# A change to a kernel

A Trainium2 kernel in raw Bass. Each change is traced through the code before it is run; then its result is given, and at the end why.

## The inputs

From the reference program:

~~~python
kernel_name = 'mk_seq_preln_d2_jaxref_r4_53f6dd'
~~~

The reference program's inputs, by name, type and shape:

~~~text
L0_attn_x: float32 [4, 1024, 256]
L0_attn_ln_w: float32 [256]
L0_attn_ln_b: float32 [256]
L0_attn_Wi: float32 [64, 256]
L0_attn_bi: float32 [64]
L0_attn_Wf: float32 [64, 256]
L0_attn_bf: float32 [64]
L0_attn_Wz: float32 [64, 256]
L0_attn_bz: float32 [64]
L0_attn_Wo: float32 [64, 256]
L0_attn_bo: float32 [64]
L0_attn_Wp: float32 [256, 64]
L0_attn_bp: float32 [256]
L0_ffn_w12: float32 [8, 1024, 256]
L0_ffn_w3: float32 [8, 256, 512]
L0_ffn_gate_w: float32 [8, 256]
L1_attn_Q: float32 [64, 256, 16]
L1_attn_K: float32 [64, 256, 16]
L1_attn_V: float32 [64, 256, 16]
L1_attn_W: float32 [256, 64, 16]
L1_ffn_gate_w: bfloat16 [32, 256]
L1_ffn_bias: float32 [32]
L1_ffn_W1: bfloat16 [32, 256, 128]
L1_ffn_W3: bfloat16 [32, 256, 128]
L1_ffn_W2: bfloat16 [32, 128, 256]
L1_ffn_sw1: bfloat16 [128, 256]
L1_ffn_sw3: bfloat16 [128, 256]
L1_ffn_sw2: bfloat16 [256, 128]
~~~

## The kernel

This version passes the check below. Parts that the changes do not touch are left out, as marked.

~~~python
from contextlib import ExitStack
import concourse.bass as bass
from concourse import mybir
F32 = mybir.dt.float32
F32R = mybir.dt.float32r
BF16 = mybir.dt.bfloat16
I32 = mybir.dt.int32
U32 = mybir.dt.uint32
ALU = mybir.AluOpType
ACT = mybir.ActivationFunctionType
AX_X = mybir.AxisListType.X
P = 128
EPS = 1e-5
BIG = -1e30
class Steps:
    def __init__(self, eng, sem):
        self.eng, self.sem, self.base, self.n, self.i, self.per = eng, sem, 0, 0, None, 0
# ... lines 18 to 25 left out
    def done(self, ins):
        ins.then_inc(self.sem, 1)
        self.n += 1
    def sync(self):
        at = self.base + self.n
        self.eng.wait_ge(self.sem, at if self.i is None else self.i * self.per + at)
def network(nc, x_in, a_params, w12T, w3T, gate0T, wqkT, wvT, woT, swT, bias1, W1, W3, W2, out):
    B, S, D = x_in.shape
    T = B * S
# ... lines 35 to 39 left out
    NH, DQ = wqkT.shape[2], wqkT.shape[3] // 2
    N = (a_params.shape[1] - 3 * D - 4 - 2 * KD) // (4 * KD)
# ... lines 42 to 45 left out
    GT = G * P
# ... lines 47 to 52 left out
    NPAIR = NH // 2
    QT = S // P
    NC2 = S // 512
# ... lines 56 to 59 left out
    TOK, GATE = D, D + 1
    FIRST, GAP, SECOND = D + 1, D + 2, D + 3
    routed0 = nc.dram_tensor("routed0", (E0 * REGION, D + 4), F32).ap()
# ... lines 63 to 68 stand in the diff
            return ctx.enter_context(nc.sbuf_tensor(name, shape, dt))
        def sem(name):
            return ctx.enter_context(nc.semaphore(name))
        X = sb("X", [P, NT, D])
        ident = sb("ident", [P, P])
        ones = sb("ones", [P, P])
        tri = sb("tri", [P, P], BF16)
        onesb = sb("onesb", [P, P], BF16)
        identb = sb("identb", [P, P], BF16)
# ... lines 78 to 93 left out
        def place(name, shape, dt=F32):
            n = 2 if dt == BF16 else 4
            for s in shape[1:]:
                n *= s
            t = nc.alloc_sbuf_tensor_at(name, shape, dt, offset=at[0])
            at[0] += (n + 31) // 32 * 32
            assert at[0] <= arena_at + 4 * arena_size, (name, at[0] - arena_at - 4 * arena_size)
            return t
        PS = ctx.enter_context(nc.psum_tensor("PS", [P, 8, 512], F32))
# ... lines 103 to 173 left out
        BLOCKS = [(c, j) for c in range(NC2) for j in range(4 * (c + 1))]
        CHUNKS = [(t, c) for t in range(QT) for c in range(t // 4 + 1)]
        ROUND = 3
        ROUNDS = len(BLOCKS) // ROUND
        WIDTH = [512 - max(0, j * P - c * 512) for c, j in BLOCKS]
        P_SPLIT = max(sum(WIDTH[r * ROUND:(r + 1) * ROUND]) for r in range(0, ROUNDS, 2))
        P_SIZE = P_SPLIT + max(sum(WIDTH[r * ROUND:(r + 1) * ROUND]) for r in range(1, ROUNDS, 2))
        P_AT = [P_SPLIT * (m // ROUND % 2) + sum(WIDTH[m // ROUND * ROUND:m]) for m in range(len(BLOCKS))]
        ST_BANK = (4, 5, 1)
# ... lines 183 to 193 stand in the diff
        c_k1 = [place(f"c_k1_{h}", [P, S], F32R) for h in range(2)]
        c_q2 = [place(f"c_q2_{h}", [P, S], F32R) for h in range(2)]
        c_k2 = [place(f"c_k2_{h}", [P, S], F32R) for h in range(2)]
# ... lines 197 to 199 left out
        c_v = place("c_v", [P, QT, NH * DQ])
        c_vh = [place(f"c_vh_{h}", [P, QT, DQ]) for h in range(2)]
# ... lines 202 to 208 stand in the diff
        at[0] = after_tiles
        c_wqkf = place("c_wqkf", [P, KD, NH, P])
# ... lines 211 to 260 left out
        s_pass = sem("wait_passed")
# ... lines 262 to 304 left out
        s_cwo = sem("c_output_weights_loaded")
# ... lines 306 to 320 left out
        s_cmT = sem("c_max_transposed")
        s_cm = sem("c_max_rows_ready")
        s_cT = sem("c_scoresT_ready")
        s_cP = sem("c_probs_ready")
        s_cPu = sem("c_probs_multiplied")
# ... lines 326 to 332 stand in the diff
        s_dax = sem("d_sums_started")
        s_dgt = sem("d_expert_gates_taken")
# ... lines 335 to 392 left out
        def all_rstds(dve, st, t=0, n=NT):
# ... lines 394 to 397 left out
        def apply_norm(dve, t, rows, xn_ready):
            for q in range(G):
                dve.tensor_scalar(rows[:, q, :], tile_of(t, q), means[:, bass.ds(t + q, 1)], rstds[:, bass.ds(t + q, 1)],
                                  ALU.subtract, ALU.mult).then_inc(xn_ready, 1)
        def transpose_group(pe, bank, rows):
            for k in range(KD):
                for q in range(G):
                    ins = pe.transpose(PS[:, bank + k, q * P:(q + 1) * P], rows[:, q, k * P:(k + 1) * P], ident[:, :])
            return ins
# ... lines 407 to 414 stand in the diff
                table[name] = (r, at[r] + 1)
                at[r] += 1
            return table
# ... lines 418 to 444 stand in the diff
        @block.sync
        def _(sp):
# ... lines 447 to 455 left out
            for g in range(NG):
                sp.wait_ge(s_x1, (g + 1) * G)
                sp.dma_start(acc0[g * GT:(g + 1) * GT, :].rearrange("(q p) d -> p q d", p=P), X[:, g * G:(g + 1) * G, :]).then_inc(s_xs, 16)
            sp.dma_start(acc0[T:T + P, :], zeros[:, :]).then_inc(s_xs, 16)
# ... lines 460 to 462 left out
            with sp.Fori(0, E1) as r:
                sp.dma_start(routed1[bass.ds(r * C1, C1), :].rearrange("(a p) d -> p a d", p=P), b_empty[:, :, :]).then_inc(s_dz, 16)
            with sp.Fori(0, NT + C1 // P) as r:
                sp.dma_start(acc[1][bass.ds(r * P, P), :], zeros[:, :]).then_inc(s_dax, 16)
# ... lines 467 to 469 left out
            sp.sem_inc(s_pass, 1)
            for e in range(E0):
                row = sp.value_load(b_zrowi[0:1, e:e + 1], min_val=0, max_val=E0 * REGION - P)
                sp.dma_start(routed0[bass.ds(row, P), :], b_tail[:, :]).then_inc(s_bzero, 16)
# ... lines 474 to 477 left out
            with sp.Fori(0, TILES0 // 2) as i:
                for j in range(2):
# ... lines 480 to 482 left out
                    sp.dma_start(b_xt[:, j, :], routed0[bass.ds(row, P), :]).then_inc(s_bin[j], 16)
            sp.wait_ge(s_dz, 16 * E1)
            finish_stage(sp, 2)
            def stage_weights(head, h):
                for n in range(2):
# ... lines 488 to 498 stand in the diff
                    if last < NH:
                        sp.wait_ge(s_cPu, H * len(BLOCKS) + 2 * ROUND)
                        stage_v(hp * 2 + (h + 1), 1 - h)
# ... lines 502 to 531 stand in the diff
            for h in range(2):
                sp.wait_ge(s_cw[h], B * NPAIR * 32)
            sp.dma_start(d_swb[:, :], swT).then_inc(s_dl, 16)
            sp.dma_start(d_bias[:, 0, :], bias1.rearrange("(a e) -> a e", a=1).broadcast_to([P, E1])).then_inc(s_dl, 16)
            finish_stage(sp, 3)
            def load_weights(e, q):
                sp.wait_ge(s_dec, e + 1)
                sp.wait_ge(s_dec2, e + 1)
                for n, w in enumerate((W1, W3)):
                    sp.dma_start(d_wb[:, q, n * D:(n + 1) * D].rearrange("p (k i) -> p k i", k=KD),
                                 w[bass.ds(e, 1), :, :].rearrange("e (k p) i -> p (e k) i", p=P)).then_inc(s_dw[q], 16)
                sp.dma_start(d_wb[:, q, 2 * D:3 * D], W2[bass.ds(e, 1), :, :].rearrange("e i d -> i (e d)")).then_inc(s_dw[q], 16)
            def load_rows(e, q):
                sp.wait_ge(s_det, e + 1)
                sp.wait_ge(s_dgt, e * 2 + 2)
                sp.dma_start(d_xe[:, q, :, :], routed1[bass.ds(e * C1, C1), :].rearrange("(a p) d -> p a d", p=P)).then_inc(s_dxe[q], 16)
            for q in range(EBUF):
                load_weights(q, q)
            with sp.Fori(0, NG) as g:
                sp.wait_ge(s_dsa, g * (G // 2) + (G // 2 + 1))
                sp.dma_start(acc[0][bass.ds(g * GT, GT), :].rearrange("(q p) d -> p q d", p=P), X[:, bass.ds(g * G, G), :]).then_inc(s_dax, 16)
# ... lines 553 to 569 left out
        def _(pool):
# ... lines 571 to 611 left out
            pool.sem_inc(s_pass, 1)
            pool.dma_start(c_wqkf[:, :, :, :], wqkT).then_inc(s_cl, 16)
            pool.dma_start(c_wvf[:, :, :], wvT).then_inc(s_cl, 16)
            def add_rows(n, r):
# ... lines 616 to 619 left out
                pool.sem_inc(s_pass, 1)
# ... lines 621 to 624 left out
            with pool.Fori(0, TILES0 // BY - 1) as i:
                for r in range(BY):
                    add_rows(i * BY + (r + BY), r)
# ... lines 628 to 634 stand in the diff
                                       base=0, pattern=[[1, P]], channel_multiplier=-1))
            st.sync()
            pool.sem_inc(s_cset, 1)
            def copy_k(H, h):
                pool.wait_ge(s_cqs, H * 6 + 6)
                pool.sem_inc(s_pass, 1)
                pool.tensor_copy(c_k2[h][0:DQ, :], c_k1[h][0:DQ, :].bitcast(F32)).then_inc(s_ck2, 1)
            def head_adds(b, hp, h, nxt):
                H = b * NH + hp * 2 + h
                final = isinstance(hp, int) and hp == NPAIR - 1
                for m, (c, j) in enumerate(BLOCKS):
                    off = max(0, j * P - c * 512)
                    pool.wait_ge(s_cP, H * len(BLOCKS) + (m + 1 + ROUND))
                    done, p = H * len(BLOCKS) + (m + 2 * ROUND), c_p[:, P_AT[m]:P_AT[m] + WIDTH[m]]
                    if j == 0:
                        pool.wait_ge(s_cD, H * NC2 + (c + 1))
                        pool.sem_inc(s_pass, 1)
                        if c == 0:
                            pool.tensor_copy(c_den[c][:, :], p).then_inc(s_cPa, 1)
                    elif j == 1 and c > 0:
                        pool.sem_inc(s_pass, 1)
                        pool.tensor_tensor(c_den[c][:, :], c_p[:, P_AT[m - 1]:P_AT[m - 1] + WIDTH[m - 1]], p, ALU.add).then_inc(s_cPa, 2)
# ... lines 657 to 720 left out
        def _(act):
# ... lines 722 to 729 left out
            with act.Fori(0, B // 2) as p:
# ... lines 731 to 736 left out
                for g in range(4):
                    act.wait_ge(s_agate, p * 4 + (g + 1))
                    dst = (a_lf, a_li, a_z, a_o)[g]
                    fn = (ACT.Identity, ACT.Identity, ACT.Tanh, ACT.Tanh)[g]
                    src = PS[:, 2 * (g % 2):2 * (g % 2) + 2, :].rearrange("p a n -> p (a n)")
                    act.activation(dst[:, :], src, fn, bias=a_hbo[:, 0:1] if g == 3 else a_bias[:, g:g + 1],
                                   scale=0.5 if g == 3 else 1.0).then_inc(s_agev, 1)
# ... lines 744 to 775 left out
            def take_y(n, r):
                act.wait_ge(s_by, n + 1)
                act.wait_ge(s_btk, n + 3)
                if not (isinstance(n, int) and n < BY):
                    act.wait_ge(s_bst, n * 16 - 16 * (BY - 1))
                act.sem_inc(s_pass, 1)
                act.activation(b_y[:, r, :], PS[:, 6 + r % 2, 0:D], ACT.Identity, bias=zeros[:, 0:1],
                               scale=b_wt[:, r:r + 1]).then_inc(s_bye, 1)
# ... lines 784 to 803 left out
            with act.Fori(0, NPAIR) as hp:
                act.activation(c_wqk[0][:, :, bass.ds(hp * 2, 2), :], c_wqkf[:, :, bass.ds(hp * 2, 2), :], ACT.Copy).then_inc(s_cwh, 1)
                act.activation(c_wv[0][:, :, bass.ds(hp * P, P)], c_wvf[:, :, bass.ds(hp * P, P)], ACT.Copy).then_inc(s_cwh, 1)
            act.wait_ge(s_cwl, 2 * NPAIR)
# ... lines 808 to 812 left out
            def take_xT(batch, g):
                for k in range(KD):
                    act.wait_ge(s_ctp, batch * (KD * S // GT) + (g * KD + k + 1))
                    act.activation(c_xT[0][:, k, g * GT:(g + 1) * GT], PS[:, 2 + k, :], ACT.Copy).then_inc(s_cxh, 1)
            def take_v(batch, a, table):
                for t in range(QT):
                    act.wait_ge(s_cv, batch * (2 * QT) + (a * QT + t + 1))
                    act.activation(c_v[:, t, a * 512:(a + 1) * 512], PS[:, 2 + t % 2, :], ACT.Copy).then_inc(s_turn[t % 2], 1)
                for n in (QT - 2, QT - 1):
                    r, turn = table[f"V{a * QT + n}"]
                    act.wait_ge(s_turn[r], turn + 1)
                act.sem_inc(s_cve, 1)
            def take_max(H):
# ... lines 826 to 832 stand in the diff
                dst, src = ((c_q1[h][DQ:P, cols], PS[0:DQ, 0, :]), (c_q1[h][0:DQ, cols], PS[0:DQ, 0, :]),
                            (c_k1[h][0:DQ, cols], PS[DQ:P, 0, :]))[part]
                act.activation(dst, src, ACT.Copy).then_inc(s_cqs, 1)
            def probabilities(H, m):
                skip = P if WIDTH[m] == P else 0
                act.wait_ge(s_cT, H * len(BLOCKS) + (m + 1))
                act.wait_ge(s_cPu, H * len(BLOCKS) + (m // ROUND * ROUND + ROUND))
# ... lines 840 to 881 stand in the diff
            for g in range(S // GT):
                take_xT(0, g)
            for a in range(2):
                take_v(0, a, first_turns())
# ... lines 886 to 897 left out
            def router_tanhs(g, j):
                act.wait_ge(s_dtp, g + 1)
                act.activation(d_xT[j][:, :, :].rearrange("p k t -> p (k t)"),
                               PS[:, 6:8, :].rearrange("p a n -> p (a n)"), ACT.Copy).then_inc(s_dxT, 1)
                act.wait_ge(s_dsc, g + 1)
                act.activation(d_th[j][:, :, :].rearrange("p g e -> p (g e)"), PS[:, j, 0:G * E1], ACT.Tanh, scale=0.5).then_inc(s_dth, 1)
# ... lines 904 to 923 left out
            def take_y(e, half, q, reused=True):
                act.wait_ge(s_dey, e + (EBUF + 1))
                act.wait_ge(s_dgt, e * 2 + (2 * EBUF + 2))
                if reused:
                    act.wait_ge(s_dyst[q % 2], half * 32 - 32)
                act.sem_inc(s_pass, 1)
                for a in range(C1 // P):
                    act.activation(d_y[:, q % YBUF, a, :], PS[:, 4 + q % 2, a * D:(a + 1) * D], ACT.Identity,
                                   bias=zeros[:, 0:1], scale=d_gate[:, q, a:a + 1]).then_inc(s_dye, 1)
# ... lines 933 to 963 left out
        def _(dve):
# ... lines 965 to 1193 left out
            def make_xn(batch, g):
                if g:
                    dve.wait_ge(s_ctp, batch * (KD * S // GT) + g * KD)
                for q in range(G):
                    t = batch * QT + (g * G + q)
                    dve.tensor_scalar(xn[:, q, :], tile_of(t, 0), means[:, bass.ds(t, 1)], rstds[:, bass.ds(t, 1)],
                                      ALU.subtract, ALU.mult).then_inc(s_cxn, 1)
            def low_xT(batch, g):
                for k in range(KD):
                    dve.wait_ge(s_cxh, batch * (KD * S // GT) + (g * KD + k + 1))
                    dve.tensor_tensor(c_xT[1][:, k, g * GT:(g + 1) * GT], PS[:, 2 + k, :],
                                      c_xT[0][:, k, g * GT:(g + 1) * GT].bitcast(F32), ALU.subtract).then_inc(s_turn[k], 1)
            def split_lo(H, h, c, k):
                cols = slice(c * 512, (c + 1) * 512)
                dst, rows, hi = ((c_q2[h][0:DQ, cols], slice(0, DQ), c_q1[h]), (c_k1[h][DQ:P, cols], slice(DQ, P), c_k1[h]))[k]
                dve.wait_ge(s_cqs, H * 6 + (c * 3 + k + 2))
                dve.tensor_tensor(dst, PS[rows, 0, :], hi[0:DQ, cols].bitcast(F32), ALU.subtract).then_inc(s_cks, 1)
# ... lines 1211 to 1239 stand in the diff
                pair = b * NPAIR + hp
                H = pair * 2 + h
                final = isinstance(hp, int) and hp == NPAIR - 1
# ... lines 1243 to 1281 stand in the diff
                        head_steps(b, hp, h, nxt, first, par)
                pair_steps(0, True, 0)
                with dve.Fori(0, NPAIR // 2 - 1) as i:
                    for n in range(2):
                        pair_steps(i * 2 + (n + 1), False, 1 - n)
# ... lines 1287 to 1294 stand in the diff
                dve.sem_inc(s_pass, 1)
                if nxt:
                    batch_moments(b)
            for g in range(S // GT):
# ... lines 1299 to 1311 left out
            table = first_turns()
# ... lines 1313 to 1466 left out
        def _(pe):
# ... lines 1468 to 1507 left out
            def count_before(g):
                pe.wait_ge(s_boh, g + 1)
                for q in range(G):
                    dst = PS[:, 1, q * E0:(q + 1) * E0]
# ... lines 1512 to 1578 left out
            last = TILES0 - 1
# ... lines 1580 to 1585 left out
            second_layer(last, 1, expert_of(last))
            finish_stage(pe, 2)
            pe.sem_inc(s_cPu, 2 * ROUND)
            pe.sem_inc(s_cPa, 2 * ROUND)
# ... lines 1590 to 1595 stand in the diff
            def transpose_x(batch, g, table):
                pe.wait_ge(s_cxn, batch * QT + (g + 1) * G)
                for k in range(KD):
                    r, turn = table[f"X{g * KD + k}"]
                    pe.wait_ge(s_turn[r], turn)
# ... lines 1601 to 1603 left out
            def values(batch, a, table):
                for t in range(QT):
                    r, turn = table[f"V{a * QT + t}"]
                    pe.wait_ge(s_turn[r], turn)
# ... lines 1608 to 1624 left out
            def scores(H, h, n, use):
                t, c = CHUNKS[n]
                w = min(512, (t + 1) * P - c * 512)
                if n in (0, 4):
                    pe.wait_ge(s_cks, H * 4 + (4 if n else 2))
# ... lines 1630 to 1639 stand in the diff
                skip = P if WIDTH[m] == P else 0
                q = slice(c * 512 + off - skip, (c + 1) * 512)
                n = WIDTH[m] + skip
                bank = ST_BANK[m % ROUND]
                diagonal = j * P >= c * 512
                if m == 0:
                    pe.wait_ge(s_cm, H * 16 + 16)
                    pe.wait_ge(s_ck2, H + 1)
# ... lines 1648 to 1656 stand in the diff
                if m == 0:
                    pe.wait_ge(s_cvh[h], nth * 16 + 16)
                pe.wait_ge(s_cP, H * len(BLOCKS) + (m + 1 + ROUND))
                for a in range(2):
# ... lines 1661 to 1663 left out
                    first, n = (tiles[0] - t0), len(tiles)
                    if n == 2:
                        at = P_AT[m] + first * P
                        moving = c_p[:, at:at + 3 * P].rearrange("p (n q) -> p n q", n=3)[:, 0:3:2, :]
                        dst = PS[a * DQ:(a + 1) * DQ, 6 + c, 0:256].rearrange("p (n q) -> p n q", n=2)
                    else:
                        moving = c_p[:, P_AT[m] + first * P:P_AT[m] + (first + 1) * P]
                        dst = PS[a * DQ:(a + 1) * DQ, 6 + c, P:2 * P]
                    ins = pe.matmul(dst, c_vh[h][:, j, :], moving, start=(j == 0), stop=(t0 == 2 + a))
# ... lines 1673 to 1696 stand in the diff
                        scores(H + 1, 1 - h, n, table[f"M{n}"])
                def maxima_ahead(*chunks):
                    for n in chunks * more:
                        scores(H + 2, h, n, table[f"N{n}"])
# ... lines 1701 to 1706 stand in the diff
                        if j == 0:
# ... lines 1708 to 1716 stand in the diff
                    transpose_x(b + 1, 0, table)
                    maxima(7, 8)
                else:
# ... lines 1720 to 1733 stand in the diff
                    projections(0, 1, 2)
# ... lines 1735 to 1742 stand in the diff
                        pe.wait_ge(s_turn[r], turn + 1)
                projections(3, 4)
                maxima_ahead(0)
                projections(5)
# ... lines 1747 to 1765 stand in the diff
                        head_products(b, hp, h, nxt, first, par)
                pair_products(0, True, 0)
                with pe.Fori(0, NPAIR // 2 - 1) as i:
                    for n in range(2):
                        pair_products(i * 2 + (n + 1), False, 1 - n)
# ... lines 1771 to 1787 stand in the diff
            for step in range(3):
                project(0, 0, 0, step)
# ... lines 1790 to 1793 left out
                project(0, 0, 0, step)
            for step in range(3):
# ... lines 1796 to 1808 stand in the diff
            pe.wait_ge(s_cks, B * NH * 4)
            pe.wait_ge(s_dcast, 1)
# ... lines 1811 to 1830 left out
            def count_before(g):
                pe.wait_ge(s_doh, g + 1)
                for q in range(G):
                    dst = PS[:, 2, q * E1:(q + 1) * E1]
# ... lines 1835 to 1951 left out
~~~

## The check

Each version is built for the chip and then run in the instruction-level simulator with its race detector on. The run must end, and the outputs must be finite and agree with the reference within bounds. A version can fail by a data race, a semaphore race, a deadlock, NaN or inf, wrong values, a read of memory that it has not written, or a refusal by the build. The simulator fills memory that was never written with NaN and refuses most reads of bytes that still belong to an earlier tile.

## Change 1, to the kernel above

~~~diff
--- before.py
+++ after.py
@@ -63,6 +63,7 @@
     acc0 = nc.dram_tensor("acc0", (T + P, D), F32).ap()
     W_ROW = D + 1 + E1
     routed1 = nc.dram_tensor("routed1", (E1 * C1, W_ROW), F32).ap()
+    rden = nc.dram_tensor("rden", (2, S), F32).ap()
     acc = [nc.dram_tensor(f"acc1_{j}", (T + 2 * P, D), F32).ap() for j in range(2)]
     with ExitStack() as ctx:
         def sb(name, shape, dt=F32):
@@ -183,11 +184,12 @@
         at[0] = arena_at
         c_wqk = [place(f"c_wqk{n}", [P, KD, NH, P], F32R) for n in ("_hi", "_lo")]
         c_wv = [place(f"c_wv{n}", [P, KD, NH * DQ], F32R) for n in ("_hi", "_lo")]
-        c_wo = place("c_wo", [P, NPAIR, D])
+        c_wo = [place(f"c_wo_{n}", [P, D]) for n in range(2)]
         c_xT = [place(f"c_xT{n}", [P, KD, S], F32R) for n in ("_hi", "_lo")]
         c_st = [[place(f"c_st{n}_{h}", [P, KD, P], F32R) for n in ("_hi", "_lo")] for h in range(2)]
         c_maskq = place("c_maskq", [P, 512], BF16)
         c_maskk = place("c_maskk", [P, P], BF16)
+        c_pick = place("c_pick", [P, NC2, 32])
         c_mr = place("c_mr", [QT, P], F32R)
         heads_at = at[0]
         c_q1 = [place(f"c_q1_{h}", [P, S], F32R) for h in range(2)]
@@ -202,7 +204,8 @@
         c_p = place("c_p", [P, P_SIZE])
         c_den = [place(f"c_den_{c}", [P, 512]) for c in range(NC2)]
         c_max = place("c_max", [P, QT])
-        c_rden = place("c_rden", [P, 256])
+        c_rden = [place(f"c_rden_{h}", [P, P]) for h in range(2)]
+        c_rrow = place("c_rrow", [P, S])
         c_yT = [place(f"c_yT_{n}", [P, S]) for n in range(2)]
         at[0] = router_at
         c_wvf = place("c_wvf", [P, KD, NH * DQ])
@@ -326,7 +329,11 @@
         s_cPa = sem("c_probs_added")
         s_cD = sem("c_den_ready")
         s_cr = sem("c_den_inverted")
-        s_cyn = sem("c_y_normalised")
+        s_cyn = sem("c_y_taken")
+        s_cmr = sem("c_max_row_taken")
+        s_crs = sem("c_inverses_stored")
+        s_crl = sem("c_inverses_spread")
+        s_cym = sem("c_y_normalised")
         s_cz = sem("c_z_ready")
         s_turn = [sem(f"c_turn_over{r}") for r in range(2)]
         s_dz = sem("d_rows_emptied")
@@ -407,8 +414,8 @@
         def finish_stage(eng, n):
             eng.drain().then_inc(stage_end, 1)
             eng.wait_ge(stage_end, 5 * n)
-        def turns(r, heads, ahead, pairs, vs, xts):
-            return heads * (len(CHUNKS) // 2 + (1 if r == 0 else 0)) + 2 * ahead + pairs * (QT // 4) + vs * QT + xts * (S // GT)
+        def turns(heads, ahead, zs, vs, xts):
+            return heads * (len(CHUNKS) // 2) + 2 * ahead + zs + vs * QT + xts * (S // GT)
         def turn_table(order, before):
             at, table = list(before), {}
             for name, r in order:
@@ -418,27 +425,28 @@
         def head_turns(b, hp, h, nxt, first):
             final = isinstance(hp, int) and hp == NPAIR - 1
             fetch = nxt and final
-            follows, more, zs = nxt or not (final and h == 1), nxt or not final, h == 0 and not first
-            pair = b * NPAIR + hp
+            follows, more, zs = nxt or not (final and h == 1), nxt or not final, not first
             order = [(f"M{n}", n % 2) for n in (4, 5, 6)] * follows
             order += [(f"X{k}", k) for k in range(KD)] * (fetch and h == 0)
-            order += [(f"M{n}", n % 2) for n in (7, 8, 9, 10, 11)] * follows
+            order += [("M7", 1)] * follows
+            order += [(f"Z{n}", n % 2) for n in (2, 3)] * (zs and h == 1)
+            order += [(f"M{n}", n % 2) for n in (8, 9, 10, 11)] * follows
             order += [(f"X{KD + k}", k) for k in range(KD)] * (fetch and h == 0)
-            order += [("T", 0)] * follows
             order += [(f"N{n}", n % 2) for n in range(4)] * more
-            order += [(f"Z{n}", n % 2) for n in range(QT // 2)] * zs
-            return turn_table(order, [turns(r, heads=pair * 2 + (h + 1), ahead=1 if follows else 0, pairs=pair - 1 if zs else pair,
-                                            vs=b + 1, xts=b + (2 if fetch and h else 1)) for r in range(2)])
+            order += [(f"Z{n}", n % 2) for n in (0, 1)] * (zs and h == 0)
+            return turn_table(order, [turns(heads=(b * NPAIR + hp) * 2 + (h + 1), ahead=1 if follows else 0,
+                                            zs=b * (2 * NPAIR) if first else (b * NPAIR + hp) * 2 + (h - 2),
+                                            vs=b + 1, xts=b + (2 if fetch and h else 1))] * 2)
         def batch_turns(b, nxt):
             order = [(f"V{n}", n % 2) for n in range(QT)] * nxt
             order += [(f"Z{n}", n % 2) for n in range(QT // 2)]
             order += [(f"V{QT + n}", n % 2) for n in range(QT)] * nxt
-            return turn_table(order, [turns(r, heads=b * NH + (NH + 1 if nxt else NH), ahead=1 if nxt else 0, pairs=b * NPAIR + (NPAIR - 1),
-                                            vs=b + 1, xts=b + (2 if nxt else 1)) for r in range(2)])
+            return turn_table(order, [turns(heads=b * NH + (NH + 1 if nxt else NH), ahead=1 if nxt else 0, zs=b * (2 * NPAIR) + (2 * NPAIR - 2),
+                                            vs=b + 1, xts=b + (2 if nxt else 1))] * 2)
         def first_turns():
             order = [(f"X{g * KD + k}", k) for g in range(S // GT) for k in range(KD)]
             order += [(f"V{n}", n % 2) for n in range(2 * QT)]
-            order += [(f"M{n}", n % 2) for n in range(len(CHUNKS))] + [("T", 0)] + [(f"N{n}", n % 2) for n in range(4)]
+            order += [(f"M{n}", n % 2) for n in range(len(CHUNKS))] + [(f"N{n}", n % 2) for n in range(4)]
             return turn_table(order, [0, 0])
         GP = 2 * S // GT
         BW_LOADS = E0 * KD + KH + 1
@@ -488,11 +496,20 @@
                     sp.dma_start(c_st[h][n][:, :, :].bitcast(F32), c_wqk[n][:, :, bass.ds(head, 1), :].rearrange("p k a c -> p k (a c)").bitcast(F32)).then_inc(s_cw[h], 16)
             def stage_v(head, h):
                 sp.dma_start(c_vh[h][:, :, :], c_v[:, :, bass.ds(head * DQ, DQ)]).then_inc(s_cvh[h], 16)
-            def stage_max(h, use):
-                sp.wait_ge(s_turn[use[0]], use[1] + 1)
+            def stage_max(H, h):
+                sp.wait_ge(s_cmr, H + 1)
                 sp.dma_start(c_q2[h][DQ:DQ + 1, :].rearrange("a (t q) -> a t q", t=QT).bitcast(F32),
                              c_mr[:, :].bitcast(F32)).then_inc(s_cm, 16)
-            def head_operands(b, hp, h, nxt, first):
+            def stage_wo(hp, n):
+                sp.dma_start(c_wo[n][:, :], woT[:, bass.ds(hp, 1), :].rearrange("p a d -> p (a d)")).then_inc(s_cwo, 16)
+            def spread_inverses(H, h):
+                sp.wait_ge(s_cr, H + 1)
+                for c in range(NC2):
+                    sp.dma_start(rden[h:h + 1, c * 512:(c + 1) * 512].rearrange("a (g q) -> (a g) q", g=4),
+                                 c_rden[h][c:P:32, :]).then_inc(s_crs, 16)
+                sp.wait_ge(s_crs, H * 32 + 32)
+                sp.dma_start(c_rrow[h * DQ:(h + 1) * DQ, :], rden[h:h + 1, :].broadcast_to([DQ, S])).then_inc(s_crl, 16)
+            def head_operands(b, hp, h, nxt, first, par):
                 H = b * NH + hp * 2 + h
                 last = hp * 2 + h + 1 if isinstance(hp, int) else 0
                 if nxt or last < NH:
@@ -502,30 +519,38 @@
                     if nxt or last + 2 < NH:
                         sp.wait_ge(s_cqk, H * NC2 + 2 * NC2)
                         stage_weights(hp * 2 + (h + 3) if last + 2 < NH else last + 2 - NH, 1 - h)
-                    stage_max(1 - h, head_turns(b, hp, h, nxt, first)["T"])
+                if h == 1 or not first:
+                    spread_inverses(H - 1, 1 - h)
+                if nxt or last < NH:
+                    stage_max(H + 1, 1 - h)
+                if h == 1 and (nxt or last < NH):
+                    sp.wait_ge(s_cz, (b * NPAIR + hp) * (QT // 2) + QT)
+                    stage_wo(hp + 1 if last < NH else 0, 1 - par)
             def batch_operands(b, nxt):
-                def pair_operands(hp, first):
+                def pair_operands(hp, first, par):
                     for h in range(2):
-                        head_operands(b, hp, h, nxt, first)
+                        head_operands(b, hp, h, nxt, first, par)
                 sp.wait_ge(s_cve, b * 2 + 1)
                 stage_v(0, 0)
                 sp.wait_ge(s_cve, b * 2 + 2)
                 sp.sem_inc(s_pass, 1)
-                pair_operands(0, True)
-                with sp.Fori(0, NPAIR - 3) as i:
-                    pair_operands(i + 1, False)
-                for hp in (NPAIR - 2, NPAIR - 1):
-                    pair_operands(hp, False)
+                pair_operands(0, True, 0)
+                with sp.Fori(0, NPAIR // 2 - 2) as i:
+                    for n in range(2):
+                        pair_operands(i * 2 + (n + 1), False, 1 - n)
+                for hp in (NPAIR - 3, NPAIR - 2, NPAIR - 1):
+                    pair_operands(hp, False, hp % 2)
+                spread_inverses(b * NH + (NH - 1), 1)
             sp.wait_ge(s_bst, 16 * TILES0)
             for g in range(NG):
                 sp.dma_start(X[:, g * G:(g + 1) * G, :], acc0[g * GT:(g + 1) * GT, :].rearrange("(q p) d -> p q d", p=P)).then_inc(s_x[g], 16)
-            sp.dma_start(c_wo[:, :, :], woT).then_inc(s_cwo, 16)
+            stage_wo(0, 0)
             sp.wait_ge(s_cwl, 2 * NPAIR)
             for h in range(2):
                 stage_weights(h, h)
             sp.wait_ge(s_cqk, NC2)
             stage_weights(2, 0)
-            stage_max(0, first_turns()["T"])
+            stage_max(0, 0)
             with sp.Fori(0, B - 1) as b:
                 batch_operands(b, True)
             batch_operands(B - 1, False)
@@ -628,7 +653,10 @@
             finish_stage(pool, 2)
             st.done(pool.memset(c_maskq[:, :], 0.0))
             st.done(pool.memset(c_maskk[:, :], 0.0))
-            st.sync()
+            st.done(pool.memset(c_pick[:, :, :], 0.0))
+            st.sync()
+            for c in range(NC2):
+                st.done(pool.memset(c_pick[:, c, :].rearrange("p (n s) -> p n s", s=NC2)[:, :, c], 1.0))
             st.done(pool.affine_select(out=c_maskq[:, 512 - P:512], in_=c_maskq[:, 512 - P:512], compare_op=ALU.is_ge, fill=1.0,
                                        base=0, pattern=[[-1, P]], channel_multiplier=1))
             st.done(pool.affine_select(out=c_maskk[:, :], in_=c_maskk[:, :], compare_op=ALU.is_ge, fill=1.0,
@@ -826,7 +854,15 @@
                 act.wait_ge(s_cmT, H + 1)
                 if not (isinstance(H, int) and H == 0):
                     act.wait_ge(s_cm, H * 16)
-                act.activation(c_mr[:, :], PS[0:QT, 2, 0:P], ACT.Copy, scale=-1.0).then_inc(s_turn[0], 1)
+                act.activation(c_mr[:, :], PS[0:QT, 6, 384:512], ACT.Copy, scale=-1.0).then_inc(s_cmr, 1)
+            def take_y(H, pair, h, c, yT):
+                act.wait_ge(s_cPu, H * len(BLOCKS) + (2 * ROUND + (4, len(BLOCKS))[c]))
+                if h == 0 and c == 0:
+                    act.wait_ge(s_cz, pair * (QT // 2) + QT // 2)
+                for a in range(2):
+                    dst = yT[h * DQ:(h + 1) * DQ, c * 512:(c + 1) * 512].rearrange("p (n a q) -> p n a q", n=2, a=2)[:, :, a, :]
+                    act.activation(dst, PS[a * DQ:(a + 1) * DQ, 6 + c, 0:256].rearrange("p (n q) -> p n q", n=2),
+                                   ACT.Copy).then_inc(s_cyn, 1)
             def split_hi(H, h, c, part):
                 cols = slice(c * 512, (c + 1) * 512)
                 act.wait_ge(s_cqk, H * NC2 + (c + 1))
@@ -840,42 +876,52 @@
                 act.wait_ge(s_cPa, H * len(BLOCKS) + (m // ROUND * ROUND + ROUND))
                 act.activation(c_p[:, P_AT[m]:P_AT[m] + WIDTH[m]], PS[:, ST_BANK[m % ROUND], skip:skip + WIDTH[m]], ACT.Exp,
                                scale=ATT_SCALE).then_inc(s_cP, 1)
-            def head_exps(b, hp, h, nxt):
-                H = b * NH + hp * 2 + h
+            def head_exps(b, hp, h, nxt, first, par):
+                pair = b * NPAIR + hp
+                H = pair * 2 + h
                 final = isinstance(hp, int) and hp == NPAIR - 1
                 fetch = nxt and final and h == 0
                 follows, more = nxt or not (final and h == 1), nxt or not final
-                for m in (3, 4, 5):
+                def splits_hi(c, *parts):
+                    for part in parts * more:
+                        split_hi(H + 2, h, c, part)
+                probabilities(H, 3)
+                if h == 1 or not first:
+                    take_y(H - 1, pair + (h - 1), 1 - h, 1, c_yT[par if h else 1 - par])
+                for m in (4, 5):
                     probabilities(H, m)
                 if fetch:
                     take_xT(b + 1, 0)
-                for m in (6, 7, 8):
+                else:
+                    splits_hi(0, 0, 1)
+                for m in (6, 7):
                     probabilities(H, m)
+                if not fetch:
+                    splits_hi(0, 2)
+                probabilities(H, 8)
                 if fetch:
                     take_xT(b + 1, 1)
-                if more:
-                    for part in range(3):
-                        split_hi(H + 2, h, 0, part)
+                    splits_hi(0, 0, 1, 2)
+                take_y(H, pair, h, 0, c_yT[par])
                 probabilities(H, 9)
                 if follows:
                     take_max(H + 1)
                 for m in (10, 11):
                     probabilities(H, m)
-                if more:
-                    for part in range(3):
-                        split_hi(H + 2, h, 1, part)
+                splits_hi(1, 0, 1, 2)
                 if follows:
                     for m in (0, 1, 2):
                         probabilities(H + 1, m)
             def batch_exps(b, nxt):
-                def pair_exps(hp):
+                def pair_exps(hp, first, par):
                     for h in range(2):
-                        head_exps(b, hp, h, nxt)
-                pair_exps(0)
+                        head_exps(b, hp, h, nxt, first, par)
+                pair_exps(0, True, 0)
                 with act.Fori(0, NPAIR // 2 - 1) as i:
                     for n in range(2):
-                        pair_exps(i * 2 + (n + 1))
-                pair_exps(NPAIR - 1)
+                        pair_exps(i * 2 + (n + 1), False, 1 - n)
+                pair_exps(NPAIR - 1, False, 1)
+                take_y(b * NH + (NH - 1), b * NPAIR + (NPAIR - 1), 1, 1, c_yT[1])
                 if nxt:
                     for a in range(2):
                         take_v(b + 1, a, batch_turns(b, nxt))
@@ -1211,29 +1257,27 @@
             def maximum(H, n, table, name):
                 t, c = CHUNKS[n]
                 w = min(512, (t + 1) * P - c * 512)
-                dst = c_max[:, t:t + 1]
+                dst, src = c_max[:, t:t + 1], PS[:, 2 + n % 2, 0:w]
                 dve.wait_ge(s_cS, H * len(CHUNKS) + (n + 1))
                 if (t + 1) * P > (c + 1) * 512:
-                    dve.tensor_reduce(dst, PS[:, 2 + n % 2, 0:w], AX_X, ALU.max).then_inc(s_turn[n % 2], 1)
+                    dve.tensor_reduce(dst, src, AX_X, ALU.max).then_inc(s_turn[n % 2], 1)
                     return
                 if c:
                     r, turn = table[f"{name}{n - 1}"]
                     dve.wait_ge(s_turn[r], turn + 1)
                 dve.sem_inc(s_pass, 1)
-                dve.tensor_tensor_reduce(PS[:, 2 + n % 2, 0:w], PS[:, 2 + n % 2, 0:w], c_maskq[:, 512 - w:512], 1.0,
-                                         dst if c else BIG, ALU.add, ALU.max, dst).then_inc(s_turn[n % 2], 1)
-            def normalise_y(H, h, c, yT):
-                dve.wait_ge(s_cD, H * NC2 + (c + 1 + NC2))
-                dve.wait_ge(s_cyn, H * (2 * NC2) + (2 * c + 2 * NC2))
-                dve.reciprocal(c_rden[:, :], PS[:, 6 + c, 256:512]).then_inc(s_cr, 1)
-                dve.wait_ge(s_cr, H * NC2 + (c + 1))
-                for a in range(2):
-                    dst = yT[h * DQ:(h + 1) * DQ, c * 512:(c + 1) * 512].rearrange("p (n a q) -> p n a q", n=2, a=2)[:, :, a, :]
-                    dve.tensor_tensor(dst, PS[a * DQ:(a + 1) * DQ, 6 + c, 0:256].rearrange("p (n q) -> p n q", n=2),
-                                      c_rden[a * DQ:(a + 1) * DQ, :].rearrange("p (n q) -> p n q", n=2), ALU.mult).then_inc(s_cyn, 1)
-            def add_z(b, pair):
-                for n in range(QT // 2):
-                    dve.wait_ge(s_cz, pair * (QT // 2) + (n + 1))
+                dve.tensor_tensor_reduce(src, src, c_maskq[:, 512 - w:512], 1.0, dst if c else BIG, ALU.add, ALU.max, dst).then_inc(s_turn[n % 2], 1)
+            def invert(H, h):
+                dve.wait_ge(s_cD, H * NC2 + 2 * NC2)
+                dve.reciprocal(c_rden[h][:, :], PS[:, 6, 256:384]).then_inc(s_cr, 1)
+            def normalise_y(pair, yT):
+                dve.wait_ge(s_cyn, pair * (4 * NC2) + 6 * NC2)
+                dve.wait_ge(s_crl, pair * 32 + 32)
+                dve.sem_inc(s_pass, 1)
+                dve.tensor_tensor(yT[:, :], yT[:, :], c_rrow[:, :], ALU.mult).then_inc(s_cym, 1)
+            def add_z(b, pair, units):
+                for n in units:
+                    dve.wait_ge(s_cz, pair * (QT // 2) + (n + 1 + QT))
                     x = X[:, bass.ds(b * QT + 2 * n, 2), :].rearrange("p a d -> p (a d)")
                     dve.scalar_tensor_tensor(x, PS[:, 2 + n % 2, :], Z_SCALE, x, ALU.mult, ALU.add).then_inc(s_turn[n % 2], 1)
             def head_steps(b, hp, h, nxt, first, par):
@@ -1243,39 +1287,47 @@
                 fetch = nxt and final and h == 0
                 follows, more = nxt or not (final and h == 1), nxt or not final
                 table = head_turns(b, hp, h, nxt, first)
+                def maxima(*chunks):
+                    for n in chunks * follows:
+                        maximum(H + 1, n, table, "M")
+                def maxima_ahead(*chunks):
+                    for n in chunks * more:
+                        maximum(H + 2, n, table, "N")
                 if fetch:
                     for r in range(2):
                         dve.wait_ge(s_cvh[r], b * (16 * NPAIR) + 16 * NPAIR)
                     dve.sem_inc(s_pass, 1)
                     make_xn(b + 1, 0)
-                if follows:
-                    for n in (4, 5, 6):
-                        maximum(H + 1, n, table, "M")
+                maxima(4, 5, 6)
                 if fetch:
                     low_xT(b + 1, 0)
-                if follows:
-                    for n in (7, 8):
-                        maximum(H + 1, n, table, "M")
+                if h == 1 or not first:
+                    invert(H - 1, 1 - h)
+                maxima(7)
+                if h == 1 and not first:
+                    add_z(b, pair - 1, (2, 3))
+                maxima(8)
                 if fetch:
                     make_xn(b + 1, 1)
-                if h == 1 or not first:
-                    normalise_y(H - 1, 1 - h, 1, c_yT[par if h else 1 - par])
-                if follows:
-                    for n in (9, 10, 11):
-                        maximum(H + 1, n, table, "M")
-                if fetch:
+                    maxima(9, 10, 11)
                     low_xT(b + 1, 1)
-                if more:
                     for k in range(2):
                         split_lo(H + 2, h, 0, k)
-                    for n in range(4):
-                        maximum(H + 2, n, table, "N")
-                normalise_y(H, h, 0, c_yT[par])
-                if more:
-                    for k in range(2):
-                        split_lo(H + 2, h, 1, k)
+                else:
+                    maxima(9)
+                    for k in range(2 * more):
+                        split_lo(H + 2, h, 0, k)
+                        maxima(10 + k)
+                    if not more:
+                        maxima(10, 11)
+                maxima_ahead(0, 1)
                 if h == 0 and not first:
-                    add_z(b, pair - 1)
+                    normalise_y(pair - 1, c_yT[1 - par])
+                maxima_ahead(2, 3)
+                for k in range(2 * more):
+                    split_lo(H + 2, h, 1, k)
+                if h == 0 and not first:
+                    add_z(b, pair - 1, (0, 1))
             def batch_steps(b, nxt):
                 def pair_steps(hp, first, par):
                     for h in range(2):
@@ -1287,8 +1339,9 @@
                 pair_steps(NPAIR - 1, False, 1)
                 if not nxt:
                     all_rstds(dve, st, 0, NT - QT)
-                normalise_y(b * NH + (NH - 1), 1, 1, c_yT[1])
-                add_z(b, b * NPAIR + (NPAIR - 1))
+                invert(b * NH + (NH - 1), 1)
+                normalise_y(b * NPAIR + (NPAIR - 1), c_yT[1])
+                add_z(b, b * NPAIR + (NPAIR - 1), range(QT // 2))
                 for n in (QT // 2 - 2, QT // 2 - 1):
                     r, turn = batch_turns(b, nxt)[f"Z{n}"]
                     dve.wait_ge(s_turn[r], turn + 1)
@@ -1590,6 +1643,7 @@
             pe.sem_inc(s_cP, ROUND)
             pe.sem_inc(s_cyn, 2 * NC2)
             pe.sem_inc(s_cD, NC2)
+            pe.sem_inc(s_cz, QT)
             for r in range(2):
                 pe.sem_inc(s_turn[r], 1)
             parts = ((0, 0), (1, 0), (0, 1))
@@ -1630,10 +1684,13 @@
                 pe.wait_ge(s_turn[use[0]], use[1])
                 pe.matmul(PS[:, 2 + n % 2, 0:max(w, 256)], c_q1[h][:, t * P:(t + 1) * P], c_k1[h][:, c * 512:c * 512 + max(w, 256)],
                           start=True, stop=True).then_inc(s_cS, 1)
-            def transpose_max(H, use, last):
-                for r, turn in (use, (last[0], last[1] + 1)):
-                    pe.wait_ge(s_turn[r], turn)
-                pe.transpose(PS[0:QT, 2, 0:P], c_max[:, :], ident[:, :]).then_inc(s_cmT, 1)
+            def transpose_max(H, table):
+                for n in (10, 11):
+                    r, turn = table[f"M{n}"]
+                    pe.wait_ge(s_turn[r], turn + 1)
+                if not (isinstance(H, int) and H == 0):
+                    pe.wait_ge(s_cmr, H)
+                pe.transpose(PS[0:QT, 6, 384:512], c_max[:, :], ident[:, :]).then_inc(s_cmT, 1)
             def scores_t(H, h, m):
                 c, j = BLOCKS[m]
                 off = 512 - WIDTH[m]
@@ -1648,9 +1705,12 @@
                 pe.wait_ge(s_cP, H * len(BLOCKS) + (m + 1))
                 pe.matmul(PS[:, bank, 0:n], c_k1[h][:, j * P:(j + 1) * P], c_q1[h][:, q], start=True, stop=False)
                 ins = pe.matmul(PS[:, bank, 0:n], c_k2[h][:, j * P:(j + 1) * P], c_q2[h][:, q], start=False, stop=not diagonal)
-                if diagonal:
-                    ins = pe.matmul(PS[:, bank, skip:skip + P], identb[:, :], c_maskk[:, :], start=False, stop=True)
-                ins.then_inc(s_cT, 1)
+                if not diagonal:
+                    ins.then_inc(s_cT, 1)
+            def mask_t(*blocks):
+                for m in blocks:
+                    skip = P if WIDTH[m] == P else 0
+                    pe.matmul(PS[:, ST_BANK[m % ROUND], skip:skip + P], identb[:, :], c_maskk[:, :], start=False, stop=True).then_inc(s_cT, 1)
             def outputs(H, nth, h, m):
                 c, j = BLOCKS[m]
                 t0 = max(0, j - 4 * c)
@@ -1673,24 +1733,26 @@
                 ins.then_inc(s_cPu, 1)
             def denominators(H, c):
                 pe.wait_ge(s_cPa, H * len(BLOCKS) + (2 * ROUND + (4, len(BLOCKS))[c]))
-                d = c_den[c][:, :].rearrange("p (n a q) -> p n a q", n=2, a=2)
-                for a in range(2):
-                    ins = pe.matmul(PS[a * DQ:(a + 1) * DQ, 6 + c, 256:512].rearrange("p (n q) -> p n q", n=2),
-                                    ones[:, 0:DQ], d[:, :, a, :], start=True, stop=True)
+                if c == 0:
+                    pe.wait_ge(s_cr, H)
+                for g in range(4):
+                    ins = pe.matmul(PS[g * 32:(g + 1) * 32, 6, 256:384], c_pick[:, c, :], c_den[c][:, g * P:(g + 1) * P],
+                                    start=(c == 0), stop=(c == NC2 - 1))
                 ins.then_inc(s_cD, 1)
-            def z_of(pair, hp, yT, n, use):
+            def z_of(pair, q, n, use):
                 pe.wait_ge(s_turn[use[0]], use[1])
+                pe.wait_ge(s_cwo, pair * 16 + 16)
                 for a in range(2):
                     t = 2 * n + a
-                    ins = pe.matmul(PS[:, 2 + n % 2, a * D:(a + 1) * D], yT[:, t * P:(t + 1) * P],
-                                    c_wo[:, bass.ds(hp, 1), :].rearrange("p a d -> p (a d)"), start=True, stop=True)
+                    ins = pe.matmul(PS[:, 2 + n % 2, a * D:(a + 1) * D], c_yT[q][:, t * P:(t + 1) * P],
+                                    c_wo[q][:, :], start=True, stop=True)
                 ins.then_inc(s_cz, 1)
             def head_products(b, hp, h, nxt, first, par):
                 pair = b * NPAIR + hp
                 H = pair * 2 + h
                 final = isinstance(hp, int) and hp == NPAIR - 1
                 fetch = nxt and final and h == 0
-                follows, more, zs = nxt or not (final and h == 1), nxt or not final, h == 0 and not first
+                follows, more, zs = nxt or not (final and h == 1), nxt or not final, not first
                 table = head_turns(b, hp, h, nxt, first)
                 def maxima(*chunks):
                     for n in chunks * follows:
@@ -1701,6 +1763,9 @@
                 def projections(*steps):
                     for n in steps * more:
                         project(H + 2, pair + 1, h, n)
+                def z_units(*units):
+                    for n in units * zs:
+                        z_of(pair - 1, 1 - par, n, table[f"Z{n}"])
                 def outputs_of(r):
                     for m in range(r * ROUND, (r + 1) * ROUND):
                         c, j = BLOCKS[m]
@@ -1708,9 +1773,12 @@
                             pe.wait_ge(s_cyn, H * (2 * NC2) + (2 * c + 2))
                         outputs(H, pair, h, m)
                 scores_t(H, h, 3)
+                mask_t(3)
                 maxima(4)
                 scores_t(H, h, 4)
                 maxima(5)
+                if h == 1 or not first:
+                    denominators(H - 1, 1)
                 scores_t(H, h, 5)
                 maxima(6)
                 if fetch:
@@ -1720,14 +1788,17 @@
                     projections(0)
                     maxima(7)
                     projections(1)
+                    if h == 1:
+                        z_units(2, 3)
+                    projections(2)
                     maxima(8)
-                    projections(2)
                 outputs_of(0)
                 scores_t(H, h, 6)
                 maxima(9)
                 scores_t(H, h, 7)
                 maxima(10)
                 scores_t(H, h, 8)
+                mask_t(8)
                 maxima(11)
                 if fetch:
                     transpose_x(b + 1, 1, table)
@@ -1735,8 +1806,9 @@
                 outputs_of(1)
                 for m in (9, 10, 11):
                     scores_t(H, h, m)
+                mask_t(9, 10, 11)
                 if follows:
-                    transpose_max(H + 1, table["T"], table["M11"])
+                    transpose_max(H + 1, table)
                 if fetch:
                     for k in range(KD):
                         r, turn = table[f"X{KD + k}"]
@@ -1747,19 +1819,18 @@
                 maxima_ahead(1)
                 denominators(H, 0)
                 outputs_of(2)
-                maxima_ahead(2, 3)
+                maxima_ahead(2)
                 if follows:
-                    for m in (0, 1, 2):
+                    scores_t(H + 1, 1 - h, 0)
+                maxima_ahead(3)
+                if follows:
+                    for m in (1, 2):
                         scores_t(H + 1, 1 - h, m)
-                if zs:
-                    pe.wait_ge(s_cyn, pair * (4 * NC2) + 2 * NC2)
-                    for n in (0, 1):
-                        z_of(pair - 1, hp - 1, c_yT[1 - par], n, table[f"Z{n}"])
+                    mask_t(0, 1, 2)
                 outputs_of(3)
-                denominators(H, 1)
-                if zs:
-                    for n in (2, 3):
-                        z_of(pair - 1, hp - 1, c_yT[1 - par], n, table[f"Z{n}"])
+                if h == 0 and zs:
+                    pe.wait_ge(s_cym, pair)
+                    z_units(0, 1)
             def batch_products(b, nxt):
                 def pair_products(hp, first, par):
                     for h in range(2):
@@ -1771,17 +1842,17 @@
                 pair_products(NPAIR - 1, False, 1)
                 pair = b * NPAIR + (NPAIR - 1)
                 table = batch_turns(b, nxt)
+                denominators(b * NH + (NH - 1), 1)
                 if nxt:
                     values(b + 1, 0, table)
-                pe.wait_ge(s_cyn, pair * (4 * NC2) + 6 * NC2)
+                pe.wait_ge(s_cym, pair + 1)
                 for n in range(QT // 2):
-                    z_of(pair, NPAIR - 1, c_yT[1], n, table[f"Z{n}"])
+                    z_of(pair, 1, n, table[f"Z{n}"])
                 if nxt:
                     values(b + 1, 1, table)
             table = first_turns()
             for g in range(S // GT):
                 transpose_x(0, g, table)
-            pe.wait_ge(s_cwo, 16)
             pe.wait_ge(s_cwl, 2 * NPAIR)
             for a in range(2):
                 values(0, a, table)
@@ -1796,13 +1867,14 @@
                 project(1, 0, 1, step)
             for n in range(4, len(CHUNKS)):
                 scores(0, 0, n, table[f"M{n}"])
-            transpose_max(0, table["T"], table["M11"])
+            transpose_max(0, table)
             for step in range(3, 6):
                 project(1, 0, 1, step)
             for n in range(4):
                 scores(1, 1, n, table[f"N{n}"])
             for m in range(ROUND):
                 scores_t(0, 0, m)
+            mask_t(0, 1, 2)
             with pe.Fori(0, B - 1) as b:
                 batch_products(b, True)
             batch_products(B - 1, False)
~~~

### Trace

1. Hunks in order.
- New DRAM `rden` (2,S).
- `c_wo` becomes two [P,D] slots. New `c_pick` [P,NC2,32]; `c_rden` becomes two [P,P]; new `c_rrow` [P,S].
- New semaphores `s_cmr`, `s_crs`, `s_crl`, `s_cym`; `s_cyn` now means "y taken".
- `turns`/`head_turns`/`batch_turns`: T goes; Z splits into (0,1) at h=0 and (2,3) at h=1.
- SP: `stage_max` waits on `s_cmr`; adds `stage_wo`, `spread_inverses`.
- Pool: fills `c_pick`.
- ACT: `take_max` reads bank 6 columns 384:512; `take_y` reads banks 6 and 7; `split_hi` moves earlier.
- DVE: `invert` reads bank 6 columns 256:384; `normalise_y` works in SBUF; `add_z` is split.
- PE: seeds `s_cz` with QT; `transpose_max` goes to bank 6; `mask_t` is separate; `denominators` accumulate in bank 6, columns 256:384; `z_of` is moved.

2. Space. The shapes imply D=256 (`a*D` twice in 512), QT=8, S=1024, NC2=2 and 12 blocks; NH=16 and NPAIR=8 are taken as the working size. `c_wo` goes from 8 KiB to 2 KiB per partition, `c_pick` adds 256 B, `c_rrow` adds 4 KiB, and `c_rden` stays at 1 KiB. The net is a shrink of 1792 B.

3. Does the denominator accumulation survive other `start` flags in bank 6? `c_pick[:, c, m]` is 1 where m%2==c, so c=0 fills even rows and puts zeros in odd ones; c=1 must add. The Trainium skill's PSUM page says a start clears the bits of the bank in the written quadrants. After `denominators(H, 0)` come `outputs_of(2)` and `outputs_of(3)`, m=6..11, all c=1 and bank 7. `denominators(H, 1)` follows `maxima(5)` of the next head, before its `outputs_of(0)`. `transpose_max` comes before `denominators(H, 0)` and after m=3, the last bank-6 output. No start falls between, so the sums are right.

4. Spread rows. Row g*32+c holds the sum of query tile c*4+g, and `c_rden[h][c:P:32, :]` goes to `rden[h, c*512+g*128+q]`. `c_rrow` has head h on rows h*64.., matching `yT`. Layout agrees.

5. Masks. Diagonal blocks are m=0..3 and 8..11. `mask_t(3)`, `(8)`, `(9,10,11)` and `(0,1,2)` cover them, in order of `s_cT`; banks 4, 5, 1 receive no other start in between.

6. Turn counts. Before pair p, h=0, Z per bank is 2(p-1), and the formula gives 2p-2. At h=1 one more makes 2p-1. With `first` it is b*16; at batch end b*16+14. PE and DVE both run M7, Z2, Z3, M8 at h=1, and N0..3, Z0, Z1 at h=0.

7. Seeds. `s_cz` starts at 8, so `add_z` waiting pair*4+n+1+8 is exact. `take_y` waits pair*4+4, which is real pair*4-4: z of pair-2 finished, so its `c_yT` slot is free. `stage_wo` waits pair*4+8: z of pair-1 finished, so slot 1-par is free. `s_cyn` has 4 per head and a seed of 4; outputs of H wait for `take_y(H-1,c)`.

8. Can moved `split_hi` overwrite live operands of the same parity? Parts 0 and 1 write `c_q1[h]` columns 0:512 after probabilities 5; those columns are last read by m=3. Part 2 writes `c_k1[h]` columns 0:512 after probabilities 7; those are last read by m=7 (c=1, j=3). `probabilities` waits `s_cT`, which closes it.

9. Does `c_rrow` or `rden` get overwritten early? Pair p's head-0 spread waits `s_cr` from `invert(2p)`, which DVE issues in head 2p+1, after `normalise_y(p-1)`. That normalise waited `s_crl` at 32 per pair, so the old row was loaded and `rden` read. Free.

10. Deadlock. SP's `spread_inverses(H-1)` needs `denominators(H-1,1)`, which needs only Pool's adds of H-1. `stage_max(H+1)` follows it and feeds `scores_t(H+1,..,0)` at the end of head H. DVE runs M9, low half, M10, low half, M11; ACT's part 2 needs only `scores_t` 7, which PE issues before M10. No cycle appears.

11. Who orders accesses to bank 6 now? Before the change `normalise_y` waited for `s_cD`, and the next bank-6 outputs waited for `s_cyn`, so PE and DVE alternated; the max transpose lived in bank 2 under `s_turn`. Even `split_hi` part 2 beside `split_lo` k=0 used rows 64.. and 0..63, different quadrants.

12. After: ACT's `take_y(H, pair, h, 0, ...)` reads `PS[a * DQ:(a + 1) * DQ, 6 + c, 0:256]`, all four quadrants over its two instructions, between probabilities 8 and 9. PE's `transpose_max(H+1)` writes `PS[0:QT, 6, 384:512]`, quadrant 0. Its waits are the turns of M10 and M11 and `s_cmr >= H+1`, that is `take_max(H)`, from one head earlier. The preceding `scores_t(H,11)` needs only probabilities 8 done. M10 and M11 depend on `split_hi` parts issued before probabilities 8. So nothing makes the transpose wait for `take_y`, and nothing makes `take_y` wait for it.

13. Do different columns save it? The bytes 0:256 and 384:512 are disjoint. The PSUM page states that any two of TensorE, VectorE and ScalarE in one bank and 32-partition quadrant collide at disjoint columns too, with wrong data for the reader. Columns are therefore no protection.

14. More such pairs. `denominators(H, 0)` writes 256:384 in all quadrants with waits on `s_cPa` and `s_cr` only, while ACT's `take_max(H+1)` may still read 384:512. DVE's `invert(H-1)` reads bank 6 while PE's `outputs_of(0)` of H writes bank 6; PE reaches it after M8, whose slot turn comes from M6 when no Z or X intervenes, and DVE issues `invert` after M6. The `s_cyn` wait there covers `take_y`, not `invert`.

15. Legality. `c_pick` is fp32 against fp32 `c_den`, with 32-row outputs at partitions 0, 32, 64, 96. `rden` is written, then read after `s_crs >= H * 32 + 32`. The ACT name `take_y` is redefined, but each stage's calls stand between its own definition and the next.

16. Weighing. Values, counts and buffer lifetimes hold in what is printed. The remaining fault is unordered use of bank 6 by ACT, DVE and PE, present from the first heads. The forecast is a PSUM bank conflict reported as a race; if only overlapping bytes are compared, the version would pass.

Verdict before the run: it fails with a data race (chance of passing: 48 in 100).

### Result

The version failed with a data race.

~~~text
PsumBankConflict: PSUM bank conflict (core 0): PE WRITE(PS) and the earlier Activation READ(PS) both use PSUM bank 6, partitions 0-31, and nothing orders them: the earlier instruction is Activation instruction #403 and engine PE is only synchronized with Activation instructions through #402.
Prior Instruction I-4276 : ACT Activation wait:S[c_z_ready]>=R[Activation_tmp_4273] out=[dt.float32@c_yT_0_148_set:[[1024, 64], [256, 2], [1, 128]]] in=[dt.float32@PS_set+3072:[[4096, 64], [1, 256]], 0, 1, 0] func=ActivationFunctionType.Copy  update:S[c_y_taken]++1
Current Instruction I-12261 :  PE Matmult wait:S[c_max_row_taken]>=R[PE_tmp_12115] out=[dt.float32@PS_set+3456:[[4096, 8], [1, 128]]] in=[dt.float32@ident_set:[[128, 128], [1, 128]], dt.float32@c_max_144_set:[[8, 128], [1, 8]]] start_tensor_calc=True stop_tensor_calc=True is_transpose=True tile_size=(128, 32) tile_position=(0, 0)  update:S[c_max_transposed]++1
~~~

## Trying a fix

Step 12 found it: PE's transpose at `PS_set+3456` against Activation #403, `take_y`'s read at `PS_set+3072`. Step 14 names the companions, which need `s_cmr` and `s_cr`. Waits on PE cure all three. SP also separates the `c_wo` loads by a wait on `s_cwo`.

~~~diff
--- before.py
+++ after.py
@@ -526,4 +526,5 @@
                 if h == 1 and (nxt or last < NH):
                     sp.wait_ge(s_cz, (b * NPAIR + hp) * (QT // 2) + QT)
+                    sp.wait_ge(s_cwo, (b * NPAIR + hp) * 16 + 16)
                     stage_wo(hp + 1 if last < NH else 0, 1 - par)
             def batch_operands(b, nxt):
@@ -1793,4 +1794,5 @@
                     projections(2)
                     maxima(8)
+                pe.wait_ge(s_cr, H)
                 outputs_of(0)
                 scores_t(H, h, 6)
@@ -1808,4 +1810,5 @@
                     scores_t(H, h, m)
                 mask_t(9, 10, 11)
+                pe.wait_ge(s_cyn, H * (2 * NC2) + (2 * NC2 + 2))
                 if follows:
                     transpose_max(H + 1, table)
@@ -1818,4 +1821,6 @@
                 projections(5)
                 maxima_ahead(1)
+                if follows:
+                    pe.wait_ge(s_cmr, H + 2)
                 denominators(H, 0)
                 outputs_of(2)
~~~

PE now passes each change of reader in bank 6 only after `take_y`, `take_max` or `invert` has finished. Through PE the ACT and DVE reads are ordered too. The awaited reads depend only on PE work issued earlier, so no cycle appears. Each `c_wo` load starts after the previous one has landed. The remaining risk is a fault in left-out lines or in the later stage, hidden so far by this early stop. Chance of passing: 77 in 100.

The patched version passed the check.

The run confirms that the unordered use of bank 6 was the fault, and that the waits close it without deadlock; the patched version was not run on a chip. The patch cures it and keeps the change, giving up the overlap of PE's later work with `take_y`, `take_max` and `invert`. The forecast's "only on PE work" is false: `take_max` also waits for SP's `s_cm`. The `s_cwo` wait is unproven.

## Why change 1 failed

The deciding rule comes from the message and the PSUM page of the Trainium skill: two engines may not touch one bank and quadrant together, disjoint columns included. The passing kernel kept the transpose in bank 2 under `s_turn`, and DVE's bank-6 reads were ordered by `s_cD` and `s_cyn`. On a chip the accesses would suffer where they overlap (not run).

The trace in hindsight. Steps 12 and 13 decided it, naming the reported pair.

Step 10, "needs only `scores_t` 7", is false: ACT's part 2 also waits for `s_cqk`, and sits behind probabilities 7, which waits for `s_cPu` and `s_cPa` at H*12+9. Its "needs only Pool's adds of H-1" names that call's own wait alone: PE also issues it behind `scores_t(H, 4)`, which waits for `s_cP` at H*12+5.

Step 12, "M10 and M11 depend on `split_hi` parts", is false for fetch heads and for heads without `more`; there DVE issues them before any split, or there is none. Step 10's order, "M9, low half, M10, low half, M11", fails in the same heads.

Step 14 left out `denominators(H, 0)` against `take_y(H, ..., 0)`. In the patched version the `s_cyn` wait, placed before `if follows:`, orders that pair too, also in the last head, which has no transpose. Step 14's own two pairs are ordered by the waits for `s_cmr` and `s_cr`.

Step 7 treated the slot that `stage_wo` fills but not its semaphore. Before the patch SP had no wait on `s_cwo` itself between two `c_wo` loads, while both raise it. No run reported a fault there, and none tested its wait alone.

The first result settles step 16's doubt: bank and quadrant are compared, not bytes. Step 2 only assumed NH=16; the two 512-column halves that `take_v` writes into `c_v`, with DQ of 64, bear it out. Step 15's closure on `take_y` rested on left-out calls.

To carry over. When a change moves small results into spare columns of a PSUM bank, or moves a read of that bank to another engine, list every access to each bank and quadrant by engine and find what orders each pair from two different engines; disjoint columns give no protection.
